# A change to a kernel

A Trainium2 kernel in Tile for eight cores. Each change is traced through the code before it is run; then its result is given, and at the end why.

## The inputs

From the reference program:

~~~python
kernel_name = 'mk_macaron_d1_jaxref_r8_60652c'
_drawn_inputs = setup_float32
def setup_float32(seed: int=0):
    np.random.seed(seed)
    _w = jnp.asarray
    def _L0_attn_setup():
        import jax, jax.numpy as jnp
        import numpy as np
        B, S, D = (4, 256, 128)
        key = jax.random.key(0)
        k1, k2, k3, k4 = jax.random.split(key, 4)
        x = jax.random.normal(k1, (B, S, D), dtype=jnp.float32)
        Qw = jax.random.normal(k2, (D, D), dtype=jnp.float32) / 40
        Kw = jax.random.normal(k3, (D, D), dtype=jnp.float32) / 40
        Vw = jax.random.normal(k4, (D, D), dtype=jnp.float32) / 40
        return {'x': x, 'Qw': Qw, 'Kw': Kw, 'Vw': Vw}
    _L0_attn_in = _L0_attn_setup()
    def _L0_ffn_setup():
        import jax, jax.numpy as jnp
        import numpy as np
        B, S, D, H, E = (2, 256, 128, 512, 8)
        key = jax.random.key(0)
        k0, k1, k2, k3 = jax.random.split(key, 4)
        x = jax.random.normal(k0, (B, S, D), dtype=jnp.float32)
        router_w = jax.random.normal(k1, (E, D), dtype=jnp.float32) * 0.02
        w1 = jax.random.normal(k2, (E, D, H), dtype=jnp.float32) * 0.02
        w2 = jax.random.normal(k3, (E, H, D), dtype=jnp.float32) * 0.02
        return {'x': x, 'router_w': router_w, 'w1': w1, 'w2': w2}
    _L0_ffn_in = _L0_ffn_setup()
    _d = {'L0_attn_x': _L0_attn_in['x'], 'L0_attn_Qw': _L0_attn_in['Qw'], 'L0_attn_Kw': _L0_attn_in['Kw'], 'L0_attn_Vw': _L0_attn_in['Vw'], 'L0_ffn_router_w': _L0_ffn_in['router_w'], 'L0_ffn_w1': _L0_ffn_in['w1'], 'L0_ffn_w2': _L0_ffn_in['w2']}
    _x0 = _d['L0_attn_x']
    _d['L0_attn_x'] = jax.random.normal(jax.random.fold_in(jax.random.key(0), 1), (4, 512, 128), dtype=_x0.dtype)
    del _x0
    return _d
def setup_float32(seed=0):
    import zlib
    import numpy as np
    out = dict(_drawn_inputs(seed))
    spreads = {}
    factors = {'L0_attn_Qw': 8.0, 'L0_attn_Kw': 8.0}
    for name, (base, spread) in spreads.items():
        noise = np.random.default_rng([zlib.crc32(name.encode()), seed]).standard_normal(out[name].shape)
        drawn = base * np.exp(spread * noise) if base else spread * noise
        out[name] = jnp.asarray(drawn.astype(out[name].dtype))
    for name, factor in factors.items():
        out[name] = (out[name] * factor).astype(out[name].dtype)
    return out
def setup_inputs():
    return {k: jnp.asarray(v).astype(jnp.bfloat16) for k, v in setup_float32(0).items()}
~~~

## The kernel

This version passes the check below.

~~~python
import contextlib
import concourse.bass as bass
import concourse.tile as tile
from concourse import mybir
from concourse.libnrt import PhysicalAddress, get_dma_mask_from_physical, logical_to_physical_core_id
BF = mybir.dt.bfloat16
F32 = mybir.dt.float32
U32 = mybir.dt.uint32
ALU = mybir.AluOpType
ACTF = mybir.ActivationFunctionType
AX = mybir.AxisListType
ET = mybir.EngineType
NEG = -1.0e30
E_ = 8
STEP = 0.5
GROUPS = ((0, 2), (2, 4), (4, 6), (6, 7), (7, 8))
def input_shard_spec():
    return {"L0_attn_x": (("core_a", "core_b"), None, None)}
def route(arm, rank):
    log = arm.logical - arm.logical % 8 + rank
    phys = logical_to_physical_core_id(log, arm.node_id_4)
    dst = PhysicalAddress.from_phys(phys, node_id=arm.node_id_4)
    return dict(pid=dst.pnc, routing_id=dst.rid,
                dma_engine_mask=get_dma_mask_from_physical(int(arm) % 128, phys))
def kernel(tc, ins, outs):
    nc = tc.nc
    out = outs[0]
    x, qw, kw, vw = (ins[k] for k in ("L0_attn_x", "L0_attn_Qw", "L0_attn_Kw", "L0_attn_Vw"))
    rw, w1, w2 = (ins[k] for k in ("L0_ffn_router_w", "L0_ffn_w1", "L0_ffn_w2"))
    with contextlib.ExitStack() as st:
        const = st.enter_context(tc.tile_pool(name="const", bufs=1))
        work = st.enter_context(tc.tile_pool(name="work", bufs=2))
        hpool = st.enter_context(tc.tile_pool(name="hpool", bufs=4))
        ph = st.enter_context(tc.tile_pool(name="ph", bufs=3, space=bass.MemoryType.PSUM))
        pt = st.enter_context(tc.tile_pool(name="pt", bufs=5, space=bass.MemoryType.PSUM))
        def ct(shape, dt, name):
            return const.tile(shape, dt, name=name)
        xt = ct([128, 2, 2, 128], BF, "xt")
        rwt = ct([8, 128], BF, "rwt")
        qkv = ct([128, 3, 128], BF, "qkv")
        w1t = [ct([128, 512], BF, f"w1_{e}") for e in range(E_)]
        w2t = [ct([128, 4, 128], BF, f"w2_{e}") for e in range(E_)]
        ident = ct([128, 128], BF, "ident")
        mhalf = ct([128, 2], F32, "mhalf")
        iot = ct([128, 8], F32, "iot")
        ones = ct([128, 128], BF, "ones")
        mk = ct([128, 2, 128], BF, "mk")
        mkT = ct([128, 2, 128], BF, "mkT")
        pm = ct([128, 2, 128], BF, "pm")
        V = ct([128, 4, 129], BF, "V")
        rwT = ct([128, 8], BF, "rwT")
        Mt = ct([128, 128], BF, "Mt")
        qkT = ct([128, 2, 128], BF, "qkT")
        x1 = ct([128, 2, 128], F32, "x1")
        x2 = ct([128, 2, 128], F32, "x2")
        xT1 = ct([128, 2, 128], BF, "xT1")
        xT3 = ct([128, 2, 128], BF, "xT3")
        qT = ct([128, 2, 128], BF, "qT")
        own = [ct([128, 128], BF, f"own{t}") for t in range(2)]
        prr = [ct([128, 128], BF, f"prr{t}") for t in range(2)]
        allo = [ct([128, 8, 128], BF, f"allo{t}") for t in range(2)]
        wu = ct([128, 1], F32, "wu")
        for t in range(2):
            nc.vector.memset(allo[t][:], 0.0)
        with tc.collective(replica_groups=[list(range(8))],
                           shared_outs=[prr[0][:], prr[1][:], allo[0][:], allo[1][:]], sems=4) as cc, \
                tc.manual_schedule(engines={ET.PE, ET.Activation, ET.DVE, ET.Pool, ET.SP}):
            nc.sync.dma_start(out=xt[:].rearrange("p t h d -> p t (h d)"),
                              in_=x[:, :, :].rearrange("b (t p h) d -> p (b t) (h d)", t=2, h=2))
            nc.scalar.dma_start(out=w1t[0][:], in_=w1[0, :, :])
            nc.scalar.dma_start(out=rwt[:], in_=rw[:, :])
            nc.sync.dma_start(out=w2t[0][:], in_=w2[0, :, :].rearrange("(p c) d -> p c d", c=4))
            for e in range(1, E_):
                nc.sync.dma_start(out=w1t[e][:], in_=w1[e, :, :])
                nc.sync.dma_start(out=w2t[e][:], in_=w2[e, :, :].rearrange("(p c) d -> p c d", c=4))
            for i, w in enumerate((qw, kw, vw)):
                nc.sync.dma_start(out=qkv[:, i, :], in_=w[:, :])
            vpid = nc.vector.partition_id()
            hv = nc.vector.snap(vpid % 2)
            nc.gpsimd.memset(ident[:], 0.0)
            nc.gpsimd.memset(mhalf[:], -0.5)
            nc.gpsimd.affine_select(out=ident[:], in_=ident[:], compare_op=ALU.not_equal, fill=1.0, base=0,
                                    pattern=[[-1, 128]], channel_multiplier=1)
            nc.gpsimd.iota(out=iot[:], pattern=[[1, 8]], base=0, channel_multiplier=0,
                           allow_small_or_imprecise_dtypes=True)
            nc.scalar.activation(out=wu[:], in_=mhalf[:, 0:1], func=ACTF.Gelu)
            def router_consts():
                for i in range(2):
                    nc.gpsimd.memset(rr[i][:, 8:9], -4.0)
                    nc.gpsimd.memset(uu[i][:, 0:1], 0.5)
            def late_consts():
                nc.gpsimd.memset(ones[:], 1.0)
                nc.gpsimd.memset(V[:, :, 128:129], 1.0)
                for m, s in ((mk, 1), (mkT, -1)):
                    nc.gpsimd.memset(m[:], 0.0)
                    for i in range(2):
                        nc.gpsimd.affine_select(out=m[:, i, :], in_=m[:, i, :], compare_op=ALU.is_ge, fill=NEG,
                                                base=i - 1, pattern=[[-s, 128]], channel_multiplier=s)
            def rw_transpose():
                rps = pt.tile([128, 8], BF, name="rps", tag="pt")
                nc.tensor.transpose(rps[:], rwt[:], ident[:8, :8])
                nc.vector.tensor_copy(out=rwT[:], in_=rps[:])
            events = []
            def at(t, fn):
                events.append((t, len(events), fn))
            def ln(T, src, dst, after=None):
                c = {}
                def a():
                    c["mv"] = work.tile([128, 2], F32, name="mv")
                    c["rstd"] = work.tile([128, 1], F32, name="rstd")
                    bs = work.tile([128, 6], F32, name="bs")
                    nc.vector.bn_stats(out=bs[:], in_=src)
                    nc.vector.bn_aggr(out=c["mv"][:], in_=bs[:])
                    nc.vector.tensor_scalar(out=c["rstd"][:], in0=c["mv"][:, 1:2], scalar1=1e-5, scalar2=None,
                                            op0=ALU.add)
                def b():
                    nc.gpsimd.tensor_tensor(out=c["rstd"][:], in0=c["rstd"][:], in1=mhalf[:, 0:1], op=ALU.pow)
                def d():
                    c["xn"] = work.tile([128, 128], BF, name="xn")
                    nc.vector.tensor_scalar(out=c["xn"][:], in0=src, scalar1=c["mv"][:, 0:1], scalar2=c["rstd"][:],
                                            op0=ALU.subtract, op1=ALU.mult)
                def e():
                    c["tp"] = pt.tile([128, 128], BF, name="tp", tag="pt")
                    nc.tensor.transpose(c["tp"][:], c["xn"][:], ident[:])
                def f():
                    nc.vector.tensor_copy(out=dst, in_=c["tp"][:])
                at(T, a)
                at(T + 0.7, b)
                at(T + 1.3, d)
                at(T + 1.7, e)
                at(T + 1.9, f)
                return T + 2.2
            rr = [ct([128, 9], F32, f"rr{i}") for i in range(2)]
            uu = [ct([128, 2], F32, f"uu{i}") for i in range(2)]
            def router(T, t, xT, cw):
                cs = dict(xT=xT, cw=cw, r=rr[t], u=uu[t])
                def mm(c):
                    c["lp"] = pt.tile([128, 8], F32, name="lp", tag="pt")
                    nc.tensor.matmul(c["lp"][:], lhsT=c["xT"], rhs=rwT[:], start=True, stop=True)
                    for n, sh, dt in (("mx", 8, F32), ("nb", 1, F32), ("ix", 8, U32), ("ixf", 2, F32), ("th", 8, F32),
                                      ("z", 1, F32), ("s", 1, F32), ("ck", 2, F32)):
                        c[n] = work.tile([128, sh], dt, name=n)
                    c["eq"] = work.tile([128, 2, 8], F32, name="eq")
                def tanh(c):
                    nc.scalar.activation(out=c["th"][:], in_=c["mx"][:], func=ACTF.Tanh, bias=c["nb"][:], scale=0.5)
                def eq(c, k):
                    nc.vector.tensor_scalar(out=c["eq"][:, k, :], in0=iot[:], scalar1=c["ixf"][:, k:k + 1],
                                            scalar2=None, op0=ALU.is_equal)
                def div(c):
                    nc.vector.tensor_scalar(out=c["r"][:, 0:8], in0=c["th"][:], scalar1=-1.0, scalar2=1.0,
                                            op0=ALU.mult, op1=ALU.add)
                def div2(c):
                    nc.vector.reciprocal(out=c["r"][:, 0:8], in_=c["r"][:, 0:8])
                def zsum(c):
                    nc.vector.tensor_reduce(out=c["z"][:], in_=c["r"][:], axis=AX.X, op=ALU.add)
                def u(c):
                    nc.vector.tensor_scalar(out=c["u"][:, 1:2], in0=c["r"][:, 1:2], scalar1=-0.5, scalar2=None,
                                            op0=ALU.add)
                def ssum(c):
                    nc.vector.scalar_tensor_tensor(out=c["s"][:], in0=c["z"][:], scalar=1e-9, in1=c["r"][:, 1:2],
                                                   op0=ALU.mult, op1=ALU.add)
                stages = [
                    (0.0, mm),
                    (0.2, lambda c: nc.vector.max(out=c["mx"][:], in_=c["lp"][:])),
                    (0.4, lambda c: nc.vector.tensor_scalar(out=c["nb"][:], in0=c["mx"][:, 0:1], scalar1=-0.5,
                                                            scalar2=None, op0=ALU.mult)),
                    (0.45, tanh),
                    (0.5, lambda c: nc.vector.max_index(out=c["ix"][:], in_max=c["mx"][:], in_values=c["lp"][:])),
                    (0.7, lambda c: nc.vector.tensor_copy(out=c["ixf"][:], in_=c["ix"][:, 0:2])),
                    (0.9, lambda c: eq(c, 0)),
                    (0.95, lambda c: eq(c, 1)),
                    (1.0, div),
                    (1.2, div2),
                    (1.4, zsum),
                    (1.5, u),
                    (1.6, ssum),
                    (1.8, lambda c: nc.vector.reciprocal(out=c["s"][:], in_=c["s"][:])),
                    (2.0, lambda c: nc.vector.tensor_scalar(out=c["ck"][:], in0=c["u"][:], scalar1=c["s"][:],
                                                            scalar2=0.5, op0=ALU.mult, op1=ALU.mult)),
                    (2.2, lambda c: nc.vector.tensor_scalar(out=c["cw"][:], in0=c["eq"][:, 0, :],
                                                            scalar1=c["ck"][:, 0:1], scalar2=None, op0=ALU.mult)),
                    (2.4, lambda c: nc.vector.scalar_tensor_tensor(out=c["cw"][:], in0=c["eq"][:, 1, :],
                                                                   scalar=c["ck"][:, 1:2], in1=c["cw"][:],
                                                                   op0=ALU.mult, op1=ALU.add)),
                ]
                for dt_, fn in stages:
                    at(T + dt_, lambda fn=fn: fn(cs))
                return T + 2.6
            class Piece:
                def __init__(self, src, xT, cw, res):
                    self.src, self.xT, self.cw, self.res = src, xT, cw, res
                    self.acc, self.y, self.hT, self.done, self.ready = src, None, {}, {}, 0.0
                def head(self, e):
                    h = ph.tile([128, 4, 128], F32, name="h", tag="ph")
                    for c in range(4):
                        nc.tensor.matmul(h[:, c, :], lhsT=w1t[e][:].rearrange("d (m c) -> d c m", c=4)[:, c, :],
                                         rhs=self.xT, start=True, stop=True)
                    hT = hpool.tile([128, 4, 128], BF, name="hT")
                    nc.scalar.activation(out=hT[:], in_=h[:], func=ACTF.Gelu)
                    self.hT[e] = hT
                def tail(self, e):
                    lo, hi = next(g for g in GROUPS if g[0] <= e < g[1])
                    if e == lo:
                        self.y = pt.tile([128, hi - lo, 128], F32, name="y", tag="pt")
                    hT = self.hT.pop(e)
                    y = self.y
                    for c in range(4):
                        nc.tensor.matmul(y[:, e - lo, :], lhsT=hT[:, c, :], rhs=w2t[e][:, c, :],
                                         start=(c == 0), stop=(c == 3))
                    if e == hi - 1:
                        self.done[e] = y
                def combine(self, e):
                    lo, hi = next(g for g in GROUPS if g[1] - 1 == e)
                    y = self.done.pop(e)
                    for k in range(lo, hi):
                        if k == E_ - 1:
                            nacc = self.res
                        else:
                            nt = work.tile([128, 128], F32, name="acc", tag="acc", bufs=4)
                            nacc = nt[:]
                        nc.vector.scalar_tensor_tensor(out=nacc, in0=y[:, k - lo, :], scalar=self.cw[:, k:k + 1],
                                                       in1=self.acc, op0=ALU.mult, op1=ALU.add)
                        self.acc = nacc
            def ffn(T, steps, step=STEP, lag=2):
                end = {}
                for i, (p, e) in enumerate(steps):
                    at(T + i * step, lambda p=p, e=e: p.head(e))
                    at(T + (i + lag) * step + 0.01, lambda p=p, e=e: p.tail(e))
                    if any(g[1] - 1 == e for g in GROUPS):
                        end[p] = max(T + (i + lag) * step + 0.02, p.ready)
                        at(end[p], lambda p=p, e=e: p.combine(e))
                return end
            def exchange(t):
                for arm in tc.SwitchCoreId([ET.Pool], n=256):
                    r = route(arm, (arm.logical % 8) ^ 1)
                    cc.remote_dma(prr[t][:], own[t][:], remote_sem=cc.sems[t], **r)
                    cc.wait_inc(cc.sems[t], bin(r["dma_engine_mask"]).count("1"), acquire=[prr[t][:]])
            def gather(t):
                for arm in tc.SwitchCoreId([ET.Pool], n=256):
                    rank = arm.logical % 8
                    if rank:
                        cc.remote_dma(allo[t][:, rank, :], allo[t][:, 0, :], remote_sem=cc.sems[2 + t],
                                      **route(arm, 0))
                    else:
                        n = 0
                        for r in range(1, 8):
                            src = logical_to_physical_core_id(arm.logical + r, arm.node_id_4)
                            n += bin(get_dma_mask_from_physical(src, int(arm) % 128)).count("1")
                        cc.wait_inc(cc.sems[2 + t], n, acquire=[allo[t][:]])
                ov = out[:, :, :].rearrange("b (t p h) d -> t p b (h d)", t=2, h=2)[t]
                nc.sync.dma_start(out=ov, in_=allo[t][:].rearrange("p (b h) d -> p b (h d)", h=2))
            def build_M():
                qps = pt.tile([128, 2, 128], BF, name="qps", tag="pt")
                for i in range(2):
                    nc.tensor.transpose(qps[:, i, :], qkv[:, i, :], ident[:])
                nc.vector.tensor_copy(out=qkT[:], in_=qps[:])
                mps = pt.tile([128, 128], F32, name="mps", tag="pt")
                nc.tensor.matmul(mps[:], lhsT=qkT[:, 0, :], rhs=qkT[:, 1, :], start=True, stop=True)
                nc.vector.tensor_scalar(out=Mt[:], in0=mps[:], scalar1=float(128 ** -0.5), scalar2=None, op0=ALU.mult)
            def peer_masks():
                nc.vector.tensor_copy(out=pm[:, 0, :], in_=mk[:, bass.ds(hv, 1), :])
                nc.vector.tensor_copy(out=pm[:, 1, :], in_=mkT[:, bass.ds(hv, 1), :])
            def attn(T, t, xfer):
                c = {}
                ks = [(own[0], mk[:, 1, :], mkT[:, 1, :]), (prr[0], pm[:, 0, :], pm[:, 1, :])]
                if t:
                    ks = [(own[0], None, None), (prr[0], None, None)] + \
                         [(own[1], mk[:, 1, :], mkT[:, 1, :]), (prr[1], pm[:, 0, :], pm[:, 1, :])]
                n = len(ks)
                q = qT[:, t, :]
                def scores(i):
                    key, m, _ = ks[i]
                    nc.tensor.matmul(c["S"][:, i, :], lhsT=q, rhs=key[:], start=True, stop=m is None)
                    if m is not None:
                        nc.tensor.matmul(c["S"][:, i, :], lhsT=ident[:], rhs=m, start=False, stop=True)
                def scoresT(i):
                    key, _, mT = ks[i]
                    nc.tensor.matmul(c["ST"][:, i, :], lhsT=key[:], rhs=q, start=(i == 0), stop=False)
                    if mT is not None:
                        nc.tensor.matmul(c["ST"][:, i, :], lhsT=ident[:], rhs=mT, start=False, stop=False)
                def value(i):
                    c["v"] = pt.tile([128, 128], F32, name="vp", tag="pt")
                    nc.tensor.matmul(c["v"][:], lhsT=ks[i][0][:], rhs=qkv[:, 2, :], start=True, stop=True)
                    nc.vector.tensor_copy(out=V[:, i, 0:128], in_=c["v"][:])
                def p1():
                    c["q"] = pt.tile([128, 128], F32, name="qp", tag="pt")
                    nc.tensor.matmul(c["q"][:], lhsT=Mt[:], rhs=own[t][:], start=True, stop=True)
                    nc.vector.tensor_copy(out=q, in_=c["q"][:])
                    value(n - 2)
                def p2():
                    c["S"] = pt.tile([128, n, 128], F32, name="S", tag="pt")
                    c["ST"] = pt.tile([128, n, 128], F32, name="ST", tag="pt")
                    for i in range(n - 1):
                        scores(i)
                        scoresT(i)
                def p3():
                    scores(n - 1)
                    scoresT(n - 1)
                    nm = work.tile([128, 1], F32, name="nm")
                    dg = work.tile([128, 128], BF, name="dg")
                    nc.vector.tensor_reduce(out=nm[:], in_=c["S"][:].rearrange("p a b -> p (a b)"), axis=AX.X,
                                            op=ALU.max, negate=True)
                    nc.vector.tensor_scalar(out=dg[:], in0=ident[:], scalar1=nm[:], scalar2=None, op0=ALU.mult)
                    c["dg"] = dg
                    value(n - 1)
                def p4():
                    nc.tensor.matmul(c["ST"][:], lhsT=ones[:],
                                     rhs=c["dg"][:].unsqueeze(1).to_broadcast([128, n, 128]), start=False, stop=True)
                    c["PT"] = work.tile([128, n, 128], BF, name=f"PT{t}")
                    nc.scalar.activation(out=c["PT"][:], in_=c["ST"][:], func=ACTF.Exp)
                def p5():
                    o = pt.tile([128, 129], F32, name="o", tag="pt")
                    for i in range(n):
                        nc.tensor.matmul(o[:], lhsT=c["PT"][:, i, :], rhs=V[:, i, :], start=(i == 0),
                                         stop=(i == n - 1))
                    rl = work.tile([128, 1], F32, name="rl")
                    nc.vector.reciprocal(out=rl[:], in_=o[:, 128:129])
                    nc.vector.scalar_tensor_tensor(out=x2[:, t, :], in0=o[:, 0:128], scalar=rl[:], in1=x1[:, t, :],
                                                   op0=ALU.mult, op1=ALU.add)
                at(T, lambda: exchange(t))
                at(T + 0.05, p1)
                at(T + 0.4, p2)
                at(T + xfer, p3)
                at(T + xfer + 0.95 + 0.3 * t, p4)
                at(T + xfer + 1.5 + 0.5 * t, p5)
                return T + xfer + 2.2 + 0.5 * t
            def chain(T, t, p):
                T = ln(T, x1[:, t, :], own[t][:])
                T = attn(T, t, 1.4)
                T = ln(T, x2[:, t, :], xT3[:, t, :])
                p.ready = router(T + 0.02, t, xT3[:, t, :], p.cw)
                return T
            cw1 = [ct([128, 8], F32, f"cw1_{t}") for t in range(2)]
            cw3 = [ct([128, 8], F32, f"cw3_{t}") for t in range(2)]
            xsrc = [xt[:, t, bass.ds(hv, 1), :].rearrange("p a d -> p (a d)") for t in range(2)]
            A1 = Piece(xsrc[0], xT1[:, 0, :], cw1[0], x1[:, 0, :])
            B1 = Piece(xsrc[1], xT1[:, 1, :], cw1[1], x1[:, 1, :])
            A2 = Piece(x2[:, 0, :], xT3[:, 0, :], cw3[0], allo[0][:, 0, :])
            B2 = Piece(x2[:, 1, :], xT3[:, 1, :], cw3[1], allo[1][:, 0, :])
            def dummies(n):
                d = ph.tile([128, 4, 128], F32, name="d", tag="ph")
                for i in range(n):
                    nc.tensor.matmul(d[:, i % 4, :], lhsT=ident[:], rhs=ident[:], start=True, stop=True)
            T0 = 2.4
            for i in range(9):
                at(0.5 + 0.4 * i, lambda: dummies(4))
            Ta = ln(T0, xsrc[0], xT1[:, 0, :])
            Tb = ln(T0 + 0.6, xsrc[1], xT1[:, 1, :])
            at(Ta - 0.3, rw_transpose)
            at(0.0, router_consts)
            at(Ta, late_consts)
            A1.ready = router(Ta + 0.02, 0, xT1[:, 0, :], cw1[0])
            B1.ready = router(Tb + 0.02, 1, xT1[:, 1, :], cw1[1])
            at(Ta + 5, peer_masks)
            s1 = [(A1, 0), (A1, 1), (A1, 2), (A1, 3), (B1, 0), (A1, 4), (B1, 1), (A1, 5), (A1, 6), (A1, 7)] + \
                 [(B1, e) for e in range(2, 8)]
            end = ffn(Ta + 0.05, s1)
            at(Ta + 12.5 * STEP, build_M)
            Ta = chain(end[A1] + 0.3, 0, A2)
            Tb = chain(end[B1] + 0.3, 1, B2)
            end = ffn(Ta, [(A2, e) for e in range(8)] + [(B2, e) for e in range(8)])
            at(end[A2], lambda: gather(0))
            at(end[B2], lambda: gather(1))
            for _, _, fn in sorted(events, key=lambda v: v[:2]):
                fn()
~~~

## The check

Each version is built for the chip and then run in the instruction-level simulator with its race detector on. The run must end, and the outputs must be finite and agree with the reference within bounds. A version can fail by a data race, a semaphore race, a deadlock, NaN or inf, wrong values, a read of memory that it has not written, or a refusal by the build. The simulator fills memory that was never written with NaN and refuses most reads of bytes that still belong to an earlier tile. Tile gives a tile its slot at its first write; tiles of one tag take their slots in the order in which the code first writes them, while other ready work may be reordered; a deadlock over slots is found when the kernel is built. The race detector takes semaphore waits and drains, with what follows from them, as order. Queue order serves between TensorE's matmuls and transposes, except in the row-tile case below; on another engine it does not order a compute instruction's write after an earlier compute instruction's read, whatever the distance. It also counts as data races, when nothing orders them, two engines on one PSUM bank and 32-partition quadrant, reads included; two matmuls from different row tiles of one tiling mode into one bank and quadrant; and two Pool instructions in which different Q7 cores both read or both write the same 16 partitions, the cores being counted from each operand's start partition. A wait on an engine's compute instruction covers its earlier compute instructions. Most reads of SBUF or PSUM bytes last written under another tensor's name are refused, padding included.

## Change 1, to the kernel above

~~~diff
--- before.py
+++ after.py
@@ -99,7 +99,7 @@
             def rw_transpose():
                 rps = pt.tile([128, 8], BF, name="rps", tag="pt")
                 nc.tensor.transpose(rps[:], rwt[:], ident[:8, :8])
-                nc.vector.tensor_copy(out=rwT[:], in_=rps[:])
+                nc.scalar.copy(out=rwT[:], in_=rps[:])
             events = []
             def at(t, fn):
                 events.append((t, len(events), fn))
@@ -110,7 +110,10 @@
                     c["rstd"] = work.tile([128, 1], F32, name="rstd")
                     bs = work.tile([128, 6], F32, name="bs")
                     nc.vector.bn_stats(out=bs[:], in_=src)
-                    nc.vector.bn_aggr(out=c["mv"][:], in_=bs[:])
+                    c["bs"] = bs
+                def a2():
+                    nc.vector.bn_aggr(out=c["mv"][:], in_=c["bs"][:])
+                def a3():
                     nc.vector.tensor_scalar(out=c["rstd"][:], in0=c["mv"][:, 1:2], scalar1=1e-5, scalar2=None,
                                             op0=ALU.add)
                 def b():
@@ -125,11 +128,13 @@
                 def f():
                     nc.vector.tensor_copy(out=dst, in_=c["tp"][:])
                 at(T, a)
-                at(T + 0.7, b)
-                at(T + 1.3, d)
-                at(T + 1.7, e)
+                at(T + 0.33, a2)
+                at(T + 0.53, a3)
+                at(T + 0.6, b)
+                at(T + 1.33, d)
+                at(T + 1.65, e)
                 at(T + 1.9, f)
-                return T + 2.2
+                return T + 2.1
             rr = [ct([128, 9], F32, f"rr{i}") for i in range(2)]
             uu = [ct([128, 2], F32, f"uu{i}") for i in range(2)]
             def router(T, t, xT, cw):
@@ -249,14 +254,20 @@
                         cc.wait_inc(cc.sems[2 + t], n, acquire=[allo[t][:]])
                 ov = out[:, :, :].rearrange("b (t p h) d -> t p b (h d)", t=2, h=2)[t]
                 nc.sync.dma_start(out=ov, in_=allo[t][:].rearrange("p (b h) d -> p b (h d)", h=2))
-            def build_M():
-                qps = pt.tile([128, 2, 128], BF, name="qps", tag="pt")
-                for i in range(2):
-                    nc.tensor.transpose(qps[:, i, :], qkv[:, i, :], ident[:])
-                nc.vector.tensor_copy(out=qkT[:], in_=qps[:])
-                mps = pt.tile([128, 128], F32, name="mps", tag="pt")
-                nc.tensor.matmul(mps[:], lhsT=qkT[:, 0, :], rhs=qkT[:, 1, :], start=True, stop=True)
-                nc.vector.tensor_scalar(out=Mt[:], in0=mps[:], scalar1=float(128 ** -0.5), scalar2=None, op0=ALU.mult)
+            def build_M(T):
+                c = {}
+                def a():
+                    c["q"] = pt.tile([128, 2, 128], BF, name="qps", tag="pt")
+                    for i in range(2):
+                        nc.tensor.transpose(c["q"][:, i, :], qkv[:, i, :], ident[:])
+                def d():
+                    c["m"] = pt.tile([128, 128], F32, name="mps", tag="pt")
+                    nc.tensor.matmul(c["m"][:], lhsT=qkT[:, 0, :], rhs=qkT[:, 1, :], start=True, stop=True)
+                at(T, a)
+                at(T + 0.7, lambda: nc.vector.tensor_copy(out=qkT[:], in_=c["q"][:]))
+                at(T + 1.0, d)
+                at(T + 1.75, lambda: nc.vector.tensor_scalar(out=Mt[:], in0=c["m"][:], scalar1=float(128 ** -0.5),
+                                                            scalar2=None, op0=ALU.mult))
             def peer_masks():
                 nc.vector.tensor_copy(out=pm[:, 0, :], in_=mk[:, bass.ds(hv, 1), :])
                 nc.vector.tensor_copy(out=pm[:, 1, :], in_=mkT[:, bass.ds(hv, 1), :])
@@ -286,7 +297,6 @@
                     c["q"] = pt.tile([128, 128], F32, name="qp", tag="pt")
                     nc.tensor.matmul(c["q"][:], lhsT=Mt[:], rhs=own[t][:], start=True, stop=True)
                     nc.vector.tensor_copy(out=q, in_=c["q"][:])
-                    value(n - 2)
                 def p2():
                     c["S"] = pt.tile([128, n, 128], F32, name="S", tag="pt")
                     c["ST"] = pt.tile([128, n, 128], F32, name="ST", tag="pt")
@@ -296,37 +306,49 @@
                 def p3():
                     scores(n - 1)
                     scoresT(n - 1)
-                    nm = work.tile([128, 1], F32, name="nm")
-                    dg = work.tile([128, 128], BF, name="dg")
-                    nc.vector.tensor_reduce(out=nm[:], in_=c["S"][:].rearrange("p a b -> p (a b)"), axis=AX.X,
+                def p3b():
+                    c["nm"] = work.tile([128, 1], F32, name="nm")
+                    nc.vector.tensor_reduce(out=c["nm"][:], in_=c["S"][:].rearrange("p a b -> p (a b)"), axis=AX.X,
                                             op=ALU.max, negate=True)
-                    nc.vector.tensor_scalar(out=dg[:], in0=ident[:], scalar1=nm[:], scalar2=None, op0=ALU.mult)
-                    c["dg"] = dg
-                    value(n - 1)
+                def p3c():
+                    c["dg"] = work.tile([128, 128], BF, name="dg")
+                    nc.vector.tensor_scalar(out=c["dg"][:], in0=ident[:], scalar1=c["nm"][:], scalar2=None,
+                                            op0=ALU.mult)
                 def p4():
                     nc.tensor.matmul(c["ST"][:], lhsT=ones[:],
                                      rhs=c["dg"][:].unsqueeze(1).to_broadcast([128, n, 128]), start=False, stop=True)
                     c["PT"] = work.tile([128, n, 128], BF, name=f"PT{t}")
                     nc.scalar.activation(out=c["PT"][:], in_=c["ST"][:], func=ACTF.Exp)
                 def p5():
-                    o = pt.tile([128, 129], F32, name="o", tag="pt")
+                    c["o"] = pt.tile([128, 129], F32, name="o", tag="pt")
                     for i in range(n):
-                        nc.tensor.matmul(o[:], lhsT=c["PT"][:, i, :], rhs=V[:, i, :], start=(i == 0),
+                        nc.tensor.matmul(c["o"][:], lhsT=c["PT"][:, i, :], rhs=V[:, i, :], start=(i == 0),
                                          stop=(i == n - 1))
-                    rl = work.tile([128, 1], F32, name="rl")
-                    nc.vector.reciprocal(out=rl[:], in_=o[:, 128:129])
-                    nc.vector.scalar_tensor_tensor(out=x2[:, t, :], in0=o[:, 0:128], scalar=rl[:], in1=x1[:, t, :],
-                                                   op0=ALU.mult, op1=ALU.add)
+                def p6():
+                    c["rl"] = work.tile([128, 1], F32, name="rl")
+                    nc.vector.reciprocal(out=c["rl"][:], in_=c["o"][:, 128:129])
+                def p7():
+                    nc.vector.scalar_tensor_tensor(out=x2[:, t, :], in0=c["o"][:, 0:128], scalar=c["rl"][:],
+                                                   in1=x1[:, t, :], op0=ALU.mult, op1=ALU.add)
                 at(T, lambda: exchange(t))
                 at(T + 0.05, p1)
-                at(T + 0.4, p2)
-                at(T + xfer, p3)
-                at(T + xfer + 0.95 + 0.3 * t, p4)
-                at(T + xfer + 1.5 + 0.5 * t, p5)
-                return T + xfer + 2.2 + 0.5 * t
+                at(T + 0.25, lambda: value(n - 2))
+                at(T + 0.55, p2)
+                U = T + xfer
+                at(U, p3)
+                w = 0.27 * t
+                at(U + 0.3, p3b)
+                at(U + 0.35, lambda: value(n - 1))
+                at(U + 0.75 + w, p3c)
+                at(U + 1.05 + w, p4)
+                U += 2 * w
+                at(U + 1.75, p5)
+                at(U + 2.1, p6)
+                at(U + 2.3, p7)
+                return U + 2.6
             def chain(T, t, p):
                 T = ln(T, x1[:, t, :], own[t][:])
-                T = attn(T, t, 1.4)
+                T = attn(T, t, 1.3)
                 T = ln(T, x2[:, t, :], xT3[:, t, :])
                 p.ready = router(T + 0.02, t, xT3[:, t, :], p.cw)
                 return T
@@ -342,23 +364,26 @@
                 for i in range(n):
                     nc.tensor.matmul(d[:, i % 4, :], lhsT=ident[:], rhs=ident[:], start=True, stop=True)
             T0 = 2.4
-            for i in range(9):
-                at(0.5 + 0.4 * i, lambda: dummies(4))
+            for i in range(7):
+                at(0.5 + 0.25 * i, lambda: dummies(4))
+            at(3.55, rw_transpose)
+            at(4.2, lambda: dummies(3))
+            at(0.0, router_consts)
             Ta = ln(T0, xsrc[0], xT1[:, 0, :])
-            Tb = ln(T0 + 0.6, xsrc[1], xT1[:, 1, :])
-            at(Ta - 0.3, rw_transpose)
-            at(0.0, router_consts)
-            at(Ta, late_consts)
-            A1.ready = router(Ta + 0.02, 0, xT1[:, 0, :], cw1[0])
-            B1.ready = router(Tb + 0.02, 1, xT1[:, 1, :], cw1[1])
-            at(Ta + 5, peer_masks)
-            s1 = [(A1, 0), (A1, 1), (A1, 2), (A1, 3), (B1, 0), (A1, 4), (B1, 1), (A1, 5), (A1, 6), (A1, 7)] + \
-                 [(B1, e) for e in range(2, 8)]
-            end = ffn(Ta + 0.05, s1)
-            at(Ta + 12.5 * STEP, build_M)
+            Tb = ln(T0 + 0.61, xsrc[1], xT1[:, 1, :])
+            at(Ta + 0.3, late_consts)
+            A1.ready = router(Ta + 0.01, 0, xT1[:, 0, :], cw1[0])
+            B1.ready = router(Tb + 0.05, 1, xT1[:, 1, :], cw1[1])
+            end = ffn(Ta + 0.05, [(A1, e) for e in range(8)], step=0.5)
+            Tc = Ta + 0.05 + 8.4 * 0.5
+            end.update(ffn(Tc, [(B1, e) for e in range(8)], step=0.5))
+            peer_masks_at = Tc + 0.2
+            at(peer_masks_at, peer_masks)
+            build_M(end[A1] - 0.1)
             Ta = chain(end[A1] + 0.3, 0, A2)
             Tb = chain(end[B1] + 0.3, 1, B2)
-            end = ffn(Ta, [(A2, e) for e in range(8)] + [(B2, e) for e in range(8)])
+            end = ffn(Ta, [(A2, e) for e in range(8)])
+            end.update(ffn(max(Tb, Ta + 8 * STEP), [(B2, e) for e in range(8)]))
             at(end[A2], lambda: gather(0))
             at(end[B2], lambda: gather(1))
             for _, _, fn in sorted(events, key=lambda v: v[:2]):
~~~

### Trace

1. Inventory of the diff.
   - `rw_transpose`: the drain of `rps` (tag `pt`) moves from DVE to ACT.
   - `ln`: `a` splits into `a`, `a2`, `a3`; `bs` is kept in `c`; times shift; returns T+2.1.
   - `build_M(T)`: four events, tiles `qps` and `mps` (tag `pt`), SBUF `qkT`, `Mt`.
   - `attn`: `value(n-2)` leaves `p1`; `p3` splits into `p3`, `p3b`, `p3c`, with `value(n-1)` between them; `p5` splits into `p5`, `p6`, `p7`. `S`, `o`, `nm`, `rl` live longer.
   - `chain`: xfer 1.3.
   - Driver: fewer dummies, `rw_transpose` at 3.55, `late_consts` at Ta+0.3, A1 and B1 FFNs run one after the other, `peer_masks` at Tc+0.2, B2 starts at `max(Tb, Ta + 8 * STEP)`.

2. ACT drain. `nc.scalar.copy(out=rwT[:], in_=rps[:])` reads bf16 PSUM and writes bf16 SBUF. The Trainium skill's PSUM page lets ScalarE read any dtype at element alignment. `rwt` comes from the ACT DMA and `ident` from Pool, both issued earlier. Could the ACT read collide with the next user of that bank? The tile's release covers its accessor, so the PE write that reuses the slot waits for ACT. The first reader of `rwT` is router A's `mm` at 4.51, after 3.55.

3. First LN pair, with Ta's call at 2.4 and Tb's at 3.01.
   - A: a 2.40, a2 2.73, a3 2.93, b 3.00, d 3.73, e 4.05, f 4.30; it returns 4.50.
   - B: a 3.01, a2 3.34, a3 3.54, b 3.61, d 4.34, e 4.66, f 4.91; it returns 5.11.
   - Each stage follows the writer of its input: `bs`, then `mv`, then `rstd` on DVE, Pool in place, then DVE. The DVE steps are dependent, and Tile places their waits.
   - Tags `mv`, `rstd`, `bs`, `xn` have two buffers and two users. A third LN first writes at 9.37, long after both.

4. Routers and the first FFNs.
   - Router A at 4.51 reads xT1 half 0 (4.30) and writes its last `cw` at 6.91; ready is 7.11. Router B at 5.16 reads half 1 (4.91); last write 7.56, ready 7.76.
   - A1 heads run from 4.55 in steps of 0.5, tails from 5.56. Combines of e=1 and e=3 both fall at 7.11. Does the accumulator chain get reversed by the tie? The sort's second key is the insertion index, and e=1 is entered first. Tail 3 is at 7.06, so both groups are complete.
   - Tail 5 is 8.06 against combine 8.07; the last tail is 9.06 against 9.07, so `end[A1]` = 9.07.
   - Tc = 8.75. B1 combines fall at 10.27, 11.27, 12.27, 12.77, 13.27. The separate `end` dictionaries are merged by `end.update`, with distinct Piece keys.
   - `hT`: at 8.75 A7 and B0 are live; in steady state two or three of four slots. `acc` has four slots, and A1's chain ends before B1's starts.

5. `build_M` is called with 8.97: qps 8.97, copy to `qkT` 9.67, mps 9.97, `Mt` 10.72. The first use of `Mt` is `p1` at 11.52. `peer_masks` at 8.95 follows `late_consts` at 4.80, which writes all of `mk` and `mkT`; `pm` is first read in p3 at 12.77. The `c` in `build_M` is its own dictionary.

6. Attention t=0 (n=2). The LN of `x1[:, 0, :]` starts at 9.37, after 9.07, and writes `own[0]` at 11.27. T=11.47: exchange 11.47, p1 11.52, value(0) 11.72, p2 12.02, p3 12.77, p3b 13.07, value(1) 13.12, p3c 13.52, p4 13.82, p5 14.52, p6 14.87, p7 15.07. It returns 15.37.
   - `value(1)` reads `prr[0]`, acquired by the Pool wait in `exchange`.
   - `c["nm"]`, `c["dg"]`, `c["o"]`, `c["rl"]` are each set by an earlier event.
   - Does `value(1)`'s start=True disturb open `ST`? It is another tile and so another bank; the Trainium skill's PSUM page limits the clear to the one bank.

7. Attention t=1 (n=4). LN from 13.57, `own[1]` at 15.47, T=15.67. value(2) 15.92, p2 16.22, U=16.97, p3b 17.27, value(3) 17.32, p3c 17.99, p4 18.29; U becomes 17.51, p5 19.26, p6 19.61, p7 19.81, return 20.11. `V` blocks 0 and 1 still hold t=0's values, 2 and 3 are new, and the column of ones comes from `late_consts`. `S` is 4×128×4 = 2048 bytes, one bank.

8. Could five `pt` slots run out in the written order? Live tiles:
   - Near 6.6: yA01, yA23 (both to 7.11); lpB ended at 5.66.
   - Near 9.06: qps, yA7.
   - 10.2: mps and yB01.
   - 12.02: yB45, S, ST: three. 13.26: ST, yB7.
   - 17.02: S, ST, tp: three. 17.49: ST, lp.
   - 19.48: yA01 of A2 (18.48 to 20.09), o (to 19.81), y23: three.
   - 24.22: two y tiles of B2.
   The maximum stays below five, and every reader stands earlier in written order than the allocation needing its slot. No cycle forms. `ph` has three slots with its readers in the same event.

9. Second FFN. A2: Ta = 17.47, xT3 half 0 at 17.27, router ready 20.09; tail 3 at 19.98. `end[A2]` = 21.99. B2 starts at max(22.21, 21.47) = 22.21, xT3 half 1 at 22.01, ready 24.83, tail 3 at 24.72, `end[B2]` = 26.23+0.5 = 26.73.

10. Pool order across cores. Does core 0's wait in `gather(0)` stop Pool work its peers need? Pool has b 9.97, exchange(0) 11.47, b 14.17, exchange(1) 15.67, b 15.97, b 20.71, gather(0) 21.99, gather(1) 26.73. All exchanges and all `pow` steps precede the first gather, identically on every core. Semaphores and increment counts are untouched; `prr[t]` is written once, and `own[t]` is complete before its send.

11. Values. The operations and their accumulation order are the same, and the bf16 copy on ACT is exact. The removed dummies feed no reader.

12. Weighing. The riskiest new accesses are the ACT drain of `rps` and the longer-lived `S`/`o` tiles; the first is closed by `rwT`'s reader at 4.51 and the tile's release, the second by the count of three live `pt` tiles out of five. No step leads to a failure, so the forecast is a pass, the residual doubt being slot handling in the build.

Verdict before the run: it passes the check (chance of passing: 90 in 100).

### Result

The version passed the check.

## Why change 1 passed

A near version read memory that it had not written, or went out of bounds:

~~~text
concourse.bass_interp.WorkerFailure: Worker process crashed during simulation: 1 (exit code 1), 2 (exit code 1), 3 (exit code 1), 4 (exit code 1), 5 (exit code 1), 6 (exit code 1), 7 (exit code 1), 8 (exit code 1)
Worker 1 raised RuntimeError: Attempt to read data for sbuf tensor xT3_142 (id: 39) accessed memory that's uninitialized
(The other workers' errors are in this exception's `raised`, and on stderr.)
~~~

From that version to this one:

~~~diff
--- before.py
+++ after.py
@@ -383,5 +383,6 @@
             Ta = chain(end[A1] + 0.3, 0, A2)
             Tb = chain(end[B1] + 0.3, 1, B2)
-            end = ffn(Ta, [(A2, e) for e in range(8)] + [(B2, e) for e in range(8)])
+            end = ffn(Ta, [(A2, e) for e in range(8)])
+            end.update(ffn(max(Tb, Ta + 8 * STEP), [(B2, e) for e in range(8)]))
             at(end[A2], lambda: gather(0))
             at(end[B2], lambda: gather(1))
~~~

The easiest break is the order of `xT3[:, 1, :]`: the last loop runs the events sorted by time, so event times fix the order in which the code writes instructions. With the new times A1 ends at 9.07 and B1 at 13.27. The A chain returns 17.47. The B chain starts at 13.57, leaves attention at 20.11, writes `xT3[:, 1, :]` in `f` at 20.11 + 1.9 = 22.01 and returns 22.21.

The near version ran one list, `[(A2, e) for e in range(8)] + [(B2, e) for e in range(8)]`, from 17.47. Its B2 heads 0 and 1 fell at 21.47 and 21.97, before 22.01. Their matmuls used `rhs=self.xT`, a half of `xT3` that nothing had written. That matches the message, which names `xT3_142` as uninitialized; it does not name the half, but half 0 is written at 17.27, before A2's first head at 17.47, in both versions, and the lines that differ move only B2, so it is half 1. A read written before its writer gets no dependency on it. This rule follows from the code and the message.

`end.update(ffn(max(Tb, Ta + 8 * STEP), ...))` starts B2 at 22.21, after that write.

The earlier passing kernel also used the single list. There Ta was 18.47, so B2 began at 22.47, while its `f` stood at 21.67; those timings protected it.

On a chip. No chip run of this version is shown, and a pass in the simulator leaves that open.

The trace in hindsight. Step 9 decided it: B2 starts at 22.21 and half 1 of `xT3` is written at 22.01. Step 12 did not name this place as the riskiest.

Step 6 is false in "acquired by the Pool wait in `exchange`": `cc.wait_inc` there has no `block_collective=True`, so it executes no Pool wait. Later accesses of `prr[0]` wait for the count.

Step 10 asks "Does core 0's wait in `gather(0)` stop Pool work", which presumes such a wait; that declaration holds no engine either. Its event times are right.

The other times and the tile counts recompute as stated. The pass settles the doubt over `pt` slots in the build.

To carry over. When a retimed, event-sorted schedule merges or splits work lists, compute each consumer's event time from its own producer's end, since a head placed before the transpose copy reads unwritten bytes.
